# A change to a kernel

A Trainium2 kernel in raw Bass. Each change is traced through the code before it is run; then its result is given, and at the end why.

## The inputs

From the reference program:

~~~python
kernel_name = 'mk_adaln_attn_ffn_d1_seqx_r8_e46ab3'
~~~

The reference program's inputs, by name, type and shape:

~~~text
x: float32 [32, 32, 512]
itok_B_0_15: int32 [32]
L0_cond_weights: float32 [16, 32, 32]
L0_attn_wq: float32 [512, 4096]
L0_attn_wk: float32 [512, 1024]
L0_attn_wv: float32 [512, 1024]
L0_attn_wo: float32 [4096, 512]
L0_cond2_weights: float32 [16, 32, 32]
L0_ffn_qweight: float32 [512, 512]
L0_ffn_weight_scale: float32 []
L0_ffn_bias: float32 [512]
~~~

## The kernel

This version passes the check below. Parts that the changes do not touch are left out, as marked.

~~~python
from contextlib import ExitStack
import numpy as np
import concourse.bass as bass
from concourse import mybir
F32 = mybir.dt.float32
F32R = mybir.dt.float32r
BF16 = mybir.dt.bfloat16
I32 = mybir.dt.int32
ALU = mybir.AluOpType
ACT = mybir.ActivationFunctionType
AX_X = mybir.AxisListType.X
P = 128
BATCH, T, HID = 32, 32, 512
HEADS, KV, HD = 32, 8, 128
CONDS = 16
REP = HEADS // KV
ROWS = BATCH * T
TILES = ROWS // P
BPT = P // T
KC = HID // P
HALF = ROWS // 2
TPU = TILES // 2
BPU = HALF // T
ITEMS = 1 + REP
SCALE = 1.0 / float(np.sqrt(HD))
MASKED = -1.0e30
FP8_MAX = 448.0
EXP_BITS = 0x7F800000
HALF_BIT = 0x00400000
SHIFT = float(2 ** 20)
LEAST = 1.5 * 2.0 ** 14
C_COS, C_SIN, C_SVAL, C_CSEL, C_BLOCK, C_IDENT, C_TRI, C_ONE = 0, 32, 64, 68, 100, 104, 232, 360
C_WIDTH = C_ONE + P
V_LATE = 4
BY_POOL = (1, 3)
BIAS_ROWS = 33
ITEM_BANK = [0, 1, 2, 0, 1]
def constant_table():
# ... lines 39 to 47 left out
    emb = np.concatenate([freqs, freqs], axis=-1)
    sign = np.where(np.arange(HD) < HD // 2, -1.0, 1.0).astype(np.float32)
    part = np.arange(P)
    table = np.zeros((P, C_WIDTH), np.float32)
# ... lines 52 to 60 left out
def build(nc, x, itok, cond_w, wq, wk, wv, wo, cond2_w, qweight, w_scale, bias, consts, out):
    with ExitStack() as ctx:
        def sb(name, shape, dt=F32):
            return ctx.enter_context(nc.sbuf_tensor(name, shape, dt))
        def sem(name):
            return ctx.enter_context(nc.semaphore(name))
# ... lines 67 to 71 left out
        hT_hi = sb("hT_hi", [P, KC, ROWS], F32R)
        hT_lo = sb("hT_lo", [P, KC, ROWS], F32R)
        v_all = sb("v_all", [P, TILES, KV * HD])
        wq_hi = sb("wq_hi", [P, KC, REP * HD], F32R)
        wq_lo = sb("wq_lo", [P, KC, REP * HD], F32R)
        wk_hi = sb("wk_hi", [P, KC, HD], F32R)
        wk_lo = sb("wk_lo", [P, KC, HD], F32R)
        wo_hi = sb("wo_hi", [P, REP, HID], F32R)
        wo_lo = sb("wo_lo", [P, REP, HID], F32R)
        raw_q = sb("raw_q", [P, KC, REP * HD])
        raw_k = sb("raw_k", [P, KC, HD])
        raw_o = sb("raw_o", [P, REP, HID])
        o_hi = sb("o_hi", [P, TPU, REP * P], F32R)
        o_lo = sb("o_lo", [P, TPU, REP * P], F32R)
        q_rot = sb("q_rot", [P, REP, HALF])
        k_rot = sb("k_rot", [P, HALF])
        q_cos = [sb(f"q_cos{i}", [P, HALF]) for i in range(2)]
        q_swap = [sb(f"q_swap{i}", [P, HALF]) for i in range(2)]
        s_nat = sb("s_nat", [P, TPU * REP, T])
        s_exp = sb("s_exp", [P, TPU * REP, T])
        p_tr = sb("p_tr", [P, TPU * REP, T])
        s_max = sb("s_max", [P, TPU * REP])
        s_sum = sb("s_sum", [P, TPU * REP])
        s_rec = sb("s_rec", [P, TPU * REP])
        pb_hi = sb("pb_hi", [P, TPU * REP, BPT, T], F32R)
        pb_lo = sb("pb_lo", [P, TPU * REP, BPT, T], F32R)
        v_hi = sb("v_hi", [P, TPU, HD], F32R)
        v_lo = sb("v_lo", [P, TPU, HD], F32R)
        wbd2 = sb("wbd2", [P, TILES, BPT, T])
        tok_i = sb("tok_i", [P, BATCH], I32)
        tok_f = sb("tok_f", [P, BATCH])
        tok_eq = sb("tok_eq", [P, 4, BATCH])
        w8 = sb("w8", [P, KC, HID], BF16)
        wsc = sb("wsc", [P, 1])
        y_max = sb("y_max", [P, TILES])
        f_max = sb("f_max", [P, TILES])
        col = sb("col", [P, 12])
        row = sb("row", [1, 4])
        ones_r = sb("ones_r", [BIAS_ROWS, P], F32R)
        bank = [ctx.enter_context(nc.psum_tensor(f"bank{i}", [P, 512], F32)) for i in range(8)]
        q_ps = bank[0:3]
        s_ps = bank[3]
        o_ps = bank[4:6]
        w_ps = bank[6:8]
        sel_ps = [s_ps, o_ps[0]]
        dma_const, dma_x, dma_cond, dma_wv, dma_ffn = (sem(n) for n in ("dma_const", "dma_x0", "dma_cond", "dma_wv", "dma_ffn"))
        dma_x = [dma_x] + [sem(f"dma_x{i}") for i in range(1, TILES // 2)]
        dma_qk, dma_o, dma_out = sem("dma_qk"), sem("dma_o"), sem("dma_out")
        const_done, ones_zeroed, warm_done = sem("const_done"), sem("ones_zeroed"), sem("warm_done")
        tok_step, wc_step, sel_lhs, sel_lhs_pool = sem("tok_step"), sem("wc_step"), sem("sel_lhs"), sem("sel_lhs_pool")
        sel_mm, wbd_done = sem("sel_mm"), sem("wbd_done")
        h_mm, h_hi_done, h_lo_done = sem("h_mm"), sem("h_hi_done"), sem("h_lo_done")
        wv_hi_done, wv_lo_done, v_mm, v_copied = sem("wv_hi_done"), sem("wv_lo_done"), sem("v_mm"), sem("v_copied")
        w8_scaled, w8_step, wT_mm, wT_done = sem("w8_scaled"), sem("w8_step"), sem("wT_mm"), sem("wT_done")
        qk_hi_done, qk_lo_done, wo_hi_done, wo_lo_done = (sem(n) for n in ("qk_hi_done", "qk_lo_done", "wo_hi_done", "wo_lo_done"))
        proj_mm, swap_done, rope_mul, rope_done = sem("proj_mm"), sem("swap_done"), sem("rope_mul"), sem("rope_done")
        scores_mm, soft_step, exp_done = sem("scores_mm"), sem("soft_step"), sem("exp_done")
        p_hi_done, p_lo_done, v_hi_done, v_lo_done = (sem(n) for n in ("p_hi_done", "p_lo_done", "v_hi_done", "v_lo_done"))
        pv_mm, o_hi_done, o_lo_done, wo_mm, acc_done = (sem(n) for n in ("pv_mm", "o_hi_done", "o_lo_done", "wo_mm", "acc_done"))
        y_mm, y_copied, y_amax, tail_mm, tail_vec = (sem(n) for n in ("y_mm", "y_copied", "y_amax", "tail_mm", "tail_vec"))
        y_div_done, y_exp_done, y8_magic, y8_sum, y8_done = (
            sem(n) for n in ("y_div_done", "y_exp_done", "y8_magic", "y8_sum", "y8_done"))
        bias_step, bias_done, bias_hi_done = (sem(n) for n in ("bias_step", "bias_done", "bias_hi_done"))
        f_mm, f_amax, f_kept, f_step, f_div_done, f_clip, f_back, result, result_pool = (
            sem(n) for n in ("f_mm", "f_amax", "f_kept", "f_step", "f_div_done", "f_clip", "f_back", "result", "result_pool"))
        x_rows = x.rearrange("(j b) c h -> j (b c) h", b=BPT)
        out_rows = out.rearrange("(j b) c h -> j (b c) h", b=BPT)
        wq_v = wq.rearrange("(c p) n -> p c n", p=P)
        wk_v = wk.rearrange("(c p) n -> p c n", p=P)
# ... lines 141 to 166 left out
        f_div = lambda t: v_all[:, t, HID:2 * HID]
        f_keep = v_all[:, 0, 0:HID]
        by_t = lambda a: a.rearrange("p (b t) -> p b t", t=T)
        y_t = lambda t: (raw_q if t < TPU else raw_o)[:, t % TPU, :]
        y_sum = [flat(p_tr), flat(s_nat)]
        tmp_scaled = [s_nat[:].rearrange("p a t -> p (a t)"), s_exp[:].rearrange("p a t -> p (a t)")]
        tmp_sum = p_tr[:].rearrange("p a t -> p (a t)")
        def select_pair(eng, i):
            eq_b = tok_eq[:, :, 2 * i * BPT:2 * (i + 1) * BPT].unsqueeze(3).broadcast_to([P, 4, 2 * BPT, T])
            return eng.tensor_tensor(selector[i], eq_b, csel_b, ALU.mult)
        block = ctx.enter_context(nc.Block())
        @block.sync
        def _(sp):
            sp.dma_start(tok_i[:], itok.unsqueeze(0).broadcast_to([P, BATCH])).then_inc(dma_cond, 16)
            sp.dma_start(wcond[:, :, 0:T], cond_v).then_inc(dma_cond, 16)
            sp.dma_start(wcond[:, :, T:2 * T], cond2_v).then_inc(dma_cond, 16)
            sp.dma_start(cst[:], consts).then_inc(dma_const, 16)
            sp.dma_start(wsc[:], w_scale.broadcast_to([P, 1])).then_inc(dma_cond, 16)
            for t in range(0, TILES, 2):
                sp.dma_start(xacc[:, t:t + 2, :], x_rows[t:t + 2].rearrange("t p h -> p t h")).then_inc(dma_x[t // 2], 16)
                if t == 0:
                    sp.dma_start(raw_o[:], wv_v[:, :, 0:512]).then_inc(dma_wv, 16)
            sp.wait_ge(dma_wv, 16)
            sp.dma_start(raw_q[:], wv_v[:, :, 512:1024]).then_inc(dma_wv, 16)
            sp.dma_start(raw_k[:], wk_v[:, :, 0:HD]).then_inc(dma_qk, 16)
            sp.dma_start(q_rot[:], qw_v).then_inc(dma_ffn, 16)
            def load_weights(g):
                if isinstance(g, int) and g == 0:
                    sp.wait_ge(wv_lo_done, 2 * KC)
                else:
                    sp.wait_ge(qk_lo_done, g * ITEMS)
                    sp.dma_start(raw_k[:], wk_v[:, :, bass.ds(g * HD, HD)]).then_inc(dma_qk, 16)
                sp.dma_start(raw_q[:], wq_v[:, :, bass.ds(g * REP * HD, REP * HD)]).then_inc(dma_qk, 16)
                if not (isinstance(g, int) and g == 0):
                    sp.wait_ge(wo_lo_done, g * REP)
                sp.dma_start(raw_o[:], wo_v[:, bass.ds(g * REP, REP), :]).then_inc(dma_o, 16)
            load_weights(0)
            with sp.Fori(1, KV) as g:
                load_weights(g)
            sp.wait_ge(qk_lo_done, KV * ITEMS)
            sp.dma_start(bias_row, bias.unsqueeze(0).broadcast_to([BIAS_ROWS, HID])).then_inc(dma_ffn, 16)
            for t in range(TILES):
                if t in BY_POOL:
                    sp.wait_ge(result_pool, BY_POOL.index(t) + 1)
                else:
                    sp.wait_ge(result, t + 1 - sum(p < t for p in BY_POOL))
                sp.dma_start(out_rows[t], xacc[:, t, :]).then_inc(dma_out, 16)
            sp.wait_ge(dma_out, 16 * TILES)
        @block.gpsimd
        def _(pool):
            pool.memset(pb_hi[:].bitcast(F32), 0.0)
            pool.memset(pb_lo[:].bitcast(F32), 0.0).then_inc(const_done, 1)
            def qk_lo(g):
                for k in range(ITEMS):
                    pool.wait_ge(qk_hi_done, g * ITEMS + k + 1)
                    raw, hi, lo = ((raw_k[:], wk_hi[:], wk_lo[:]) if k == 0 else
                                   (w[:, :, (k - 1) * HD:k * HD] for w in (raw_q, wq_hi, wq_lo)))
                    pool.tensor_tensor(lo, raw, hi.bitcast(F32), ALU.subtract).then_inc(qk_lo_done, 1)
            def wo_lo_split(g, heads):
                for h in heads:
                    pool.wait_ge(wo_hi_done, g * REP + h + 1)
                    pool.tensor_tensor(wo_lo[:, h, :], raw_o[:, h, :], wo_hi[:, h, :].bitcast(F32),
                                       ALU.subtract).then_inc(wo_lo_done, 1)
            def v_low(g, r):
                u = 2 * g + r
                pool.wait_ge(v_hi_done, u + 1)
                pool.tensor_tensor(v_lo[:], v_all[:, r * TPU:(r + 1) * TPU, bass.ds(g * HD, HD)],
                                   v_hi[:].bitcast(F32), ALU.subtract).then_inc(v_lo_done, 1)
            def rope_add(g, r, k):
                n = 2 * ITEMS * g + ITEMS * r + k
                b = (ITEMS * r + k) % 2
                pool.wait_ge(rope_mul, n + 1)
                if not (isinstance(g, int) and 2 * g + r == 0):
                    pool.wait_ge(scores_mm, 2 * g + r)
                else:
                    pool.wait_ge(w8_step, 3 * KC)
                dst = k_rot[:] if k == 0 else q_rot[:, k - 1, :]
                pool.tensor_tensor(dst, q_cos[b][:], q_swap[b][:], ALU.add).then_inc(rope_done, 1)
            pool.wait_ge(tok_step, 2)
            for i in (1, 3):
                select_pair(pool, i).then_inc(sel_lhs_pool, 1)
            for c in range(2 * KC):
                raw, hi, lo = ((raw_o, wo_hi, wo_lo) if c < KC else (raw_q, o_hi, o_lo))
                pool.wait_ge(wv_hi_done, c + 1)
                pool.tensor_tensor(lo[:, c % KC, :], raw[:, c % KC, :], hi[:, c % KC, :].bitcast(F32),
                                   ALU.subtract).then_inc(wv_lo_done, 1)
            qk_lo(0)
            wo_lo_split(0, range(REP))
            def stage(cur, split_wo=None, split_qk=None):
                if split_wo is not None:
                    wo_lo_split(split_wo, range(0, 2))
                rope_add(*cur, 0)
                if split_wo is not None:
                    wo_lo_split(split_wo, range(2, 4))
                for k in range(1, ITEMS):
                    rope_add(*cur, k)
                if split_qk is not None:
                    qk_lo(split_qk)
                v_low(*cur)
            stage((0, 0))
            stage((0, 1), split_qk=1)
            with pool.Fori(1, KV - 1) as g:
                stage((g, 0))
                stage((g, 1), split_wo=g, split_qk=g + 1)
            stage((KV - 1, 0))
            stage((KV - 1, 1), split_wo=KV - 1)
            for i, t in enumerate(BY_POOL):
                pool.wait_ge(f_back, i + 1)
                pool.tensor_tensor(xacc[:, t, :], f_div(t), xacc[:, t, :], ALU.add).then_inc(result_pool, 1)
        @block.scalar
        def _(act):
            act.wait_ge(dma_cond, 64)
            act.activation(wc_part[0], wcond, ACT.Copy).then_inc(wc_step, 1)
            for i in (1, 2):
                act.wait_ge(wc_step, 2 * i)
                act.activation(wc_part[i], wc_rest, ACT.Copy).then_inc(wc_step, 1)
            act.wait_ge(dma_const, 16)
            act.activation(ident_bf[:], ident, ACT.Copy).then_inc(const_done, 1)
            act.activation(tri_bf[:], cst[:, C_TRI:C_TRI + P], ACT.Copy).then_inc(const_done, 1)
            act.activation(pos_bf[:], cst[:, C_IDENT:C_IDENT + T].unsqueeze(1).broadcast_to([P, TPU * REP, T]),
                           ACT.Copy).then_inc(const_done, 1)
            def h_high(t):
                act.wait_ge(h_mm, t + 1)
                act.activation(hT_hi[:, :, t * P:(t + 1) * P], q_ps[t % 3][:].rearrange("p (c r) -> p c r", c=KC),
                               ACT.Copy).then_inc(h_hi_done, 1)
            def wv_high(c):
                raw, hi = (raw_o, wo_hi) if c < KC else (raw_q, o_hi)
                act.wait_ge(dma_wv, 16 if c < KC else 32)
                act.activation(hi[:, c % KC, :], raw[:, c % KC, :], ACT.Copy).then_inc(wv_hi_done, 1)
            for c in range(KC):
                wv_high(c)
# ... lines 298 to 301 left out
            for c in range(KC):
                act.wait_ge(dma_ffn, 16)
                if c >= 2:
                    act.wait_ge(w8_step, 3 * (c - 1))
                act.activation(tmp_scaled[c % 2], q_rot[:, c, :], ACT.Copy, scale=SHIFT).then_inc(w8_scaled, 1)
            def qk_high(g, items):
                act.wait_ge(dma_qk, 32 * (g + 1))
                for k in items:
                    if not (isinstance(g, int) and g == 0):
                        act.wait_ge(proj_mm, 2 * ITEMS * g - ITEMS + k + 1)
                    raw, hi = ((raw_k[:], wk_hi[:]) if k == 0 else
                               (w[:, :, (k - 1) * HD:k * HD] for w in (raw_q, wq_hi)))
                    act.activation(hi, raw, ACT.Copy).then_inc(qk_hi_done, 1)
            def wo_high(g, heads):
                act.wait_ge(dma_o, 16 * (g + 1))
                if isinstance(g, int) and g == 0:
                    act.wait_ge(v_mm, TILES)
                else:
                    act.wait_ge(wo_mm, 2 * TPU * g)
                for h in heads:
                    act.activation(wo_hi[:, h, :], raw_o[:, h, :], ACT.Copy).then_inc(wo_hi_done, 1)
            def swap(g, r, k):
                n = 2 * ITEMS * g + ITEMS * r + k
                b = (ITEMS * r + k) % 2
                act.wait_ge(proj_mm, n + 1)
                if not (isinstance(g, int) and 2 * g + r == 0 and k < 2):
                    act.wait_ge(rope_done, n - 1)
                ps = q_ps[ITEM_BANK[k]]
                act.activation(q_swap[b][0:P // 2, :], ps[P // 2:P, :], ACT.Copy)
                act.activation(q_swap[b][P // 2:P, :], ps[0:P // 2, :], ACT.Copy).then_inc(swap_done, 1)
            def v_high(g, r):
                u = 2 * g + r
                if not (isinstance(g, int) and u == 0):
                    act.wait_ge(pv_mm, TPU * u)
                else:
                    act.wait_ge(v_copied, 2 * TILES)
                act.activation(v_hi[:], v_all[:, r * TPU:(r + 1) * TPU, bass.ds(g * HD, HD)],
                               ACT.Copy).then_inc(v_hi_done, 1)
            def exponent(g, r):
                u = 2 * g + r
                act.wait_ge(soft_step, 7 * u + 3)
                act.activation(s_exp[:], s_nat[:], ACT.Exp, scale=SCALE).then_inc(exp_done, 1)
            def p_high(g, r):
                u = 2 * g + r
                act.wait_ge(soft_step, 7 * u + 7)
                if isinstance(g, int) and u == 0:
                    act.wait_ge(const_done, 4)
                else:
                    act.wait_ge(pv_mm, TPU * u)
                for b in range(BPT):
                    s = slice(T * b, T * b + T)
                    act.activation(pb_hi[s, :, b, :], p_tr[s, :, :], ACT.Copy).then_inc(p_hi_done, 1)
            def o_high(g, r, j):
                u = 2 * g + r
                act.wait_ge(pv_mm, TPU * u + j + 1)
                if not (isinstance(g, int) and u == 0):
                    act.wait_ge(wo_mm, TPU * u - TPU + j + 1)
                elif j == 0:
                    act.wait_ge(v_mm, 2 * TILES)
                act.activation(o_hi[:, j, :], o_ps[j % 2][:], ACT.Copy).then_inc(o_hi_done, 1)
            qk_high(0, range(ITEMS))
            wo_high(0, range(REP))
            def stage(cur, last, split_wo=None, split_qk=None, early_scores=False):
                if split_wo is not None:
                    wo_high(split_wo, range(0, 2))
                swap(*cur, 0)
                if split_wo is not None:
                    wo_high(split_wo, range(2, 4))
                swap(*cur, 1)
                swap(*cur, 2)
                if last is not None:
                    o_high(*last, 0)
                swap(*cur, 3)
                if last is not None:
                    o_high(*last, 1)
                swap(*cur, 4)
                if split_qk is not None:
                    qk_high(split_qk, range(0, 2))
                if last is not None:
                    o_high(*last, 2)
                if split_qk is not None:
                    qk_high(split_qk, range(2, 4))
                if last is not None and not early_scores:
                    o_high(*last, 3)
                if split_qk is not None:
                    qk_high(split_qk, range(4, 5))
                if last is not None:
                    v_high(*cur)
                exponent(*cur)
                if early_scores:
                    o_high(*last, 3)
                p_high(*cur)
                if last is None:
                    v_high(*cur)
            stage((0, 0), None)
            stage((0, 1), (0, 0), split_qk=1)
            with act.Fori(1, KV - 1) as g:
                stage((g, 0), (g - 1, 1))
                stage((g, 1), (g, 0), split_wo=g, split_qk=g + 1)
            stage((KV - 1, 0), (KV - 2, 1))
            stage((KV - 1, 1), (KV - 1, 0), split_wo=KV - 1, early_scores=True)
            def y_copy(t):
                act.wait_ge(y_mm, t + 1)
                if t == 0:
                    act.wait_ge(qk_lo_done, KV * ITEMS)
                    act.wait_ge(wo_lo_done, KV * REP)
                if t >= TILES - 2:
                    act.wait_ge(y_amax, t + 1)
                act.activation(y_t(t), q_ps[t % 3][:], ACT.Copy).then_inc(y_copied, 1)
            last = (KV - 1, 1)
            for t in range(TPU - 1):
# ... lines 413 to 421 left out
            for h in range(2):
                act.wait_ge(wT_mm, h + 1)
                src = o_ps[h][:].bitcast(BF16).rearrange("p (a c o) -> p a c o", a=2, c=KC)
                for i in range(2):
                    dst = wT[i][:, :, 2 * h * P:2 * (h + 1) * P].rearrange("p c (a o) -> p a c o", a=2)
                    act.activation(dst, src[:, :, 2 * i:2 * (i + 1), :], ACT.Copy).then_inc(wT_done, 1)
            y_copy(TPU + 3)
            for t in range(TILES):
                if t == 0:
                    act.wait_ge(tail_vec, 4)
                act.activation(y_div(t), y_t(t), ACT.Copy, scale=col[:, 1:2]).then_inc(y_div_done, 1)
                if t == 1:
                    act.wait_ge(tail_vec, 5)
                if t > 0:
                    act.activation(y_exp(t), y_t(t), ACT.Copy, scale=col[:, 2:3]).then_inc(y_exp_done, 1)
                if t == 1:
                    act.wait_ge(bias_done, 1)
                    act.activation(bias_parts, bias_sc, ACT.Copy).then_inc(bias_hi_done, 1)
            act.wait_ge(f_amax, 1)
            act.activation(f_keep, bank[0][:], ACT.Copy).then_inc(f_kept, 1)
            act.wait_ge(tail_vec, 9)
            def f_divide(t):
                act.activation(f_div(t), f_keep if t == 0 else bank[t][:], ACT.Copy,
                               scale=col[:, 9:10]).then_inc(f_div_done, 1)
            for t in range(TILES):
                f_divide(t)
                b = {BY_POOL[0] + 2: BY_POOL[0], BY_POOL[1] + 1: BY_POOL[1]}.get(t)
                if b is not None:
                    act.wait_ge(f_clip, b + 1)
                    act.activation(f_div(b), f_div(b), ACT.Copy, scale=col[:, 7:8]).then_inc(f_back, 1)
        @block.tensor
        def _(pe):
            def raise_clock(count):
                for _ in range(count):
                    pe.matmul(bank[7][:], warm[:, 0:P], warm, start=True, stop=True)
            pe.wait_ge(warm_done, 1)
            raise_clock(14)
            for t in range(TILES):
                pe.wait_ge(sel_lhs_pool if t // 2 % 2 else sel_lhs, t // 4 + 1)
                for i in range(3):
                    if t == 0:
# ... lines 463 to 467 left out
                if t % TPU == TPU - 1:
                    mm.then_inc(sel_mm, 1)
            for t in range(TILES):
                pe.wait_ge(wbd_done, 1 if t < TPU else 3)
                pe.wait_ge(dma_x[t // 2], 16)
                if t >= 3:
                    pe.wait_ge(h_lo_done, t - 2)
                for c in range(KC):
                    mm = pe.matmul(q_ps[t % 3][:, c * P:(c + 1) * P], xacc[:, t, c * P:(c + 1) * P],
                                   wbd1[t // TPU][:, t % TPU, :, :], start=True, stop=True)
                mm.then_inc(h_mm, 1)
            def three_pass(dst, pairs, first_wait=None):
                n = len(pairs)
                for i, ((l_hi, l_lo), (r_hi, r_lo)) in enumerate(pairs):
                    pe.matmul(dst, l_hi, r_hi, start=(i == 0), stop=False)
                    pe.matmul(dst, l_hi, r_lo, start=False, stop=False)
                    mm = pe.matmul(dst, l_lo, r_hi, start=False, stop=(i == n - 1))
                return mm
            def values(i):
                n, t = divmod(i, TILES)
                hi, lo = (wo_hi, wo_lo) if n == 0 else (o_hi, o_lo)
                if t == 0:
                    pe.wait_ge(wv_lo_done, KC * (n + 1))
                pe.wait_ge(h_lo_done, t + 1)
                if i >= 2:
                    pe.wait_ge(v_copied, i - 1)
                rows = slice(t * P, (t + 1) * P)
                three_pass(w_ps[i % 2][:], [((hT_hi[:, c, rows], hT_lo[:, c, rows]), (hi[:, c, :], lo[:, c, :]))
                                            for c in range(KC)]).then_inc(v_mm, 1)
            for i in range(2 * TILES - V_LATE):
                values(i)
            def project(g, r, items):
                u = 2 * g + r
                zero = isinstance(g, int) and u == 0
                rows = slice(r * HALF, (r + 1) * HALF)
                for k in items:
                    n = 2 * ITEMS * g + ITEMS * r + k
                    if r == 0:
                        pe.wait_ge(qk_lo_done, g * ITEMS + k + 1)
                    if not zero:
                        pe.wait_ge(rope_mul, n - 2 if k in (0, 1) else (n - 4 if k == 2 else n - 2))
                    elif k >= 3:
                        pe.wait_ge(rope_mul, n - 2)
                    w = (wk_hi, wk_lo) if k == 0 else (wq_hi, wq_lo)
                    cols = slice(0, HD) if k == 0 else slice((k - 1) * HD, k * HD)
                    three_pass(q_ps[ITEM_BANK[k]][:],
                               [((w[0][:, c, cols], w[1][:, c, cols]), (hT_hi[:, c, rows], hT_lo[:, c, rows]))
                                for c in range(KC)]).then_inc(proj_mm, 1)
            def scores(g, r):
                u = 2 * g + r
                if not (isinstance(g, int) and u == 0):
                    pe.wait_ge(soft_step, 7 * u - 6)
                else:
                    pe.wait_ge(const_done, 4)
                pe.matmul(s_ps[:], tri_bf[:], pos_bf[:], start=True, stop=False, skip_group_check=True)
                pe.wait_ge(rope_done, ITEMS * (u + 1))
                for j in range(TPU):
                    for b in range(BPT):
                        cols = slice((j * BPT + b) * T, (j * BPT + b + 1) * T)
                        mm = pe.matmul(s_ps[T * b:T * (b + 1), j * P:(j + 1) * P], k_rot[:, cols], q_rot[:, :, cols],
                                       start=False, stop=True, skip_group_check=True)
                mm.then_inc(scores_mm, 1)
            def attend(g, r, j):
                u = 2 * g + r
                if j == 0:
                    pe.wait_ge(p_lo_done, BPT * (u + 1))
                    pe.wait_ge(v_lo_done, u + 1)
                if not (isinstance(g, int) and u == 0 and j < 2):
                    pe.wait_ge(o_lo_done, TPU * u + j - 1)
                heads = slice(j * REP, (j + 1) * REP)
                three_pass(o_ps[j % 2][:], [((v_hi[:, j, :], v_lo[:, j, :]),
                                             (pb_hi[:, heads, :, :], pb_lo[:, heads, :, :]))]).then_inc(pv_mm, 1)
            def project_out(g, r, j):
                u = 2 * g + r
                if j == 0:
                    pe.wait_ge(wo_lo_done, REP * (g + 1))
                pe.wait_ge(o_lo_done, TPU * u + j + 1)
                if not (isinstance(g, int) and u == 0 and j < 2):
                    pe.wait_ge(acc_done, TPU * u + j - 1)
                elif j == 0:
                    pe.wait_ge(v_copied, 2 * TILES)
                three_pass(w_ps[j % 2][:],
                           [((o_hi[:, j, h * P:(h + 1) * P], o_lo[:, j, h * P:(h + 1) * P]),
                             (wo_hi[:, h, :], wo_lo[:, h, :])) for h in range(REP)]).then_inc(wo_mm, 1)
            def stage(cur, last, late_values=((), ()), early_scores=False):
                project(*cur, range(ITEMS - 1 if last else ITEMS))
                for i in late_values[0]:
                    values(i)
                if last is not None:
                    attend(*last, 0)
                    attend(*last, 1)
                    project(*cur, range(ITEMS - 1, ITEMS))
                    for j in range(2):
                        project_out(*last, j)
                        attend(*last, j + 2)
                        if early_scores and j == 0:
                            scores(*cur)
                if not early_scores:
                    scores(*cur)
                if last is not None:
                    project_out(*last, 2)
                    project_out(*last, 3)
                for i in late_values[1]:
                    values(i)
# ... lines 572 to 577 left out
            stage((KV - 1, 0), (KV - 2, 1))
            stage((KV - 1, 1), (KV - 1, 0), early_scores=True)
            def mix2(t):
                pe.wait_ge(acc_done, TPU * 2 * (KV - 1) + t + 1)
                if t == 0:
                    pe.wait_ge(rope_mul, 2 * ITEMS * KV)
                if t >= 3:
                    pe.wait_ge(y_copied, t - 2)
                for c in range(KC):
                    mm = pe.matmul(q_ps[t % 3][:, c * P:(c + 1) * P], xacc[:, t, c * P:(c + 1) * P],
                                   wbd2[:, t, :, :], start=True, stop=True)
                mm.then_inc(y_mm, 1)
            last = (KV - 1, 1)
            for t in range(TPU - 1):
# ... lines 592 to 607 left out
            for c in range(KC):
# ... lines 609 to 612 left out
                if c % 2:
                    mm.then_inc(wT_mm, 1)
            def spread_max(n):
                ps = s_ps if n == 0 else q_ps[0]
                pe.wait_ge(tail_vec, 5 * n + 1)
                if n == 1:
                    pe.wait_ge(f_kept, 1)
                pe.transpose(ps[0:1, 0:P], col[:, 4 * n:4 * n + 1], ident).then_inc(tail_mm, 1)
                pe.wait_ge(tail_vec, 5 * n + 2)
                pe.matmul(ps[:, P:P + 1], cst[0:1, C_ONE:C_ONE + P], row[0:1, n:n + 1],
                          start=True, stop=True).then_inc(tail_mm, 1)
            spread_max(0)
            for t in range(TILES):
                if t == 0:
# ... lines 627 to 630 left out
                    pe.wait_ge(bias_done, 2)
                    pe.matmul(bank[t][:], ones_r[:], bias_parts, start=False, stop=True).then_inc(f_mm, 1)
                else:
                    pe.matmul(bank[t][:], ones_r[:], bias_parts, start=True, stop=False)
                    pe.wait_ge(y8_done, t + 1)
                    for c in range(KC):
                        mm = pe.matmul(bank[t][:], y8[:, t, c * P:(c + 1) * P], wT[c // 2][:, c % 2, :], start=False,
                                       stop=(c == KC - 1))
                    mm.then_inc(f_mm, 1)
            spread_max(1)
        @block.vector
        def _(dve):
# ... lines 643 to 654 left out
            dve.wait_ge(wc_step, 1)
            dve.tensor_tensor(wc_rest, wcond, wc_part[0], ALU.subtract).then_inc(wc_step, 1)
            dve.wait_ge(tok_step, 2)
            select_pair(dve, 0).then_inc(sel_lhs, 1)
            dve.wait_ge(wc_step, 3)
            dve.tensor_tensor(wc_rest, wc_rest, wc_part[1], ALU.subtract).then_inc(wc_step, 1)
            select_pair(dve, 2).then_inc(sel_lhs, 1)
            for half in range(2):
                dve.wait_ge(sel_mm, half + 1)
                picked = sel_ps[half][:, 0:TPU * 64].rearrange("p (t w d) -> p t w d", w=2, d=T)
                for w, dst in enumerate((wbd1[half], wbd2[:, half * TPU:(half + 1) * TPU])):
                    dve.tensor_tensor(dst, picked[:, :, w, :].unsqueeze(2).broadcast_to([P, TPU, BPT, T]), block_b,
                                      ALU.mult).then_inc(wbd_done, 1)
            def h_low(t):
                dve.wait_ge(h_hi_done, t + 1)
                cols = slice(t * P, (t + 1) * P)
                dve.tensor_tensor(hT_lo[:, :, cols], q_ps[t % 3][:].rearrange("p (c r) -> p c r", c=KC),
                                  hT_hi[:, :, cols].bitcast(F32), ALU.subtract).then_inc(h_lo_done, 1)
            for t in range(TILES):
                h_low(t)
            def round_e4m3(dst, scaled, plain, total, done, n):
                dve.tensor_scalar(scaled.bitcast(I32), scaled.bitcast(I32), EXP_BITS, HALF_BIT,
                                  ALU.bitwise_and, ALU.bitwise_or).then_inc(done, 1)
                dve.wait_ge(done, 3 * n + 1)
                dve.scalar_tensor_tensor(out=total, in0=scaled, scalar=LEAST, in1=plain, op0=ALU.max,
                                         op1=ALU.add).then_inc(done, 1)
                dve.wait_ge(done, 3 * n + 2)
                dve.scalar_tensor_tensor(out=dst, in0=scaled, scalar=LEAST, in1=total, op0=ALU.max,
                                         op1=ALU.subtract).then_inc(done, 1)
            def v_copy(i):
                n, t = divmod(i, TILES)
                dve.wait_ge(v_mm, i + 1)
                dve.tensor_copy(v_all[:, t, n * 512:(n + 1) * 512], w_ps[i % 2][:]).then_inc(v_copied, 1)
            for i in range(2 * TILES - V_LATE):
                v_copy(i)
# ... lines 690 to 693 left out
            def rope(g, r, k):
                n = 2 * ITEMS * g + ITEMS * r + k
                b = (ITEMS * r + k) % 2
                dve.wait_ge(swap_done, n + 1)
                if not (isinstance(g, int) and 2 * g + r == 0 and k < 2):
                    dve.wait_ge(rope_done, n - 1)
                dve.tensor_tensor(by_t(q_swap[b][:]), by_t(q_swap[b][:]), sin_b, ALU.mult)
                dve.tensor_tensor(by_t(q_cos[b][:]), by_t(q_ps[ITEM_BANK[k]][:]), cos_b,
                                  ALU.mult).then_inc(rope_mul, 1)
            def soft(g, r, step):
# ... lines 704 to 711 left out
                    op = dve.tensor_reduce(s_max[:], s_nat[:], AX_X, ALU.max)
                elif step == 2:
                    op = dve.tensor_tensor(s_nat[:], s_nat[:], s_max[:].unsqueeze(2).broadcast_to([P, TPU * REP, T]),
                                           ALU.subtract)
                elif step == 3:
                    dve.wait_ge(exp_done, u + 1)
                    op = dve.tensor_reduce(s_sum[:], s_exp[:], AX_X, ALU.add)
                elif step == 4:
                    op = dve.reciprocal(s_rec[:], s_sum[:])
                elif step == 5:
                    op = dve.tensor_tensor(s_nat[:], s_exp[:], s_rec[:].unsqueeze(2).broadcast_to([P, TPU * REP, T]),
                                           ALU.mult)
                elif step == 6:
                    if not (isinstance(g, int) and u == 0):
                        dve.wait_ge(p_hi_done, BPT * u)
                    op = dve.transpose(p_tr[:].rearrange("p a t -> p (a t)"), s_nat[:].rearrange("p a t -> p (a t)"))
                op.then_inc(soft_step, 1)
            def p_low(g, r):
                u = 2 * g + r
                for b in range(BPT):
                    s = slice(T * b, T * b + T)
                    dve.wait_ge(p_hi_done, BPT * u + b + 1)
                    if b == 0 and not (isinstance(g, int) and u == 0):
                        dve.wait_ge(pv_mm, TPU * u)
                    dve.tensor_tensor(pb_lo[s, :, b, :], p_tr[s, :, :], pb_hi[s, :, b, :].bitcast(F32),
                                      ALU.subtract).then_inc(p_lo_done, 1)
            def o_low(g, r, j):
                u = 2 * g + r
                dve.wait_ge(o_hi_done, TPU * u + j + 1)
                dve.tensor_tensor(o_lo[:, j, :], o_ps[j % 2][:], o_hi[:, j, :].bitcast(F32),
                                  ALU.subtract).then_inc(o_lo_done, 1)
            def accumulate(g, r, j):
                u = 2 * g + r
                tile = r * TPU + j
                dve.wait_ge(wo_mm, TPU * u + j + 1)
                if not (isinstance(g, int) and g == 0):
                    dve.wait_ge(acc_done, TPU * u - TPU)
                dve.tensor_tensor(xacc[:, tile, :], xacc[:, tile, :], w_ps[j % 2][:], ALU.add).then_inc(acc_done, 1)
            def stage(cur, last, late_values=((), ()), early_scores=False):
                for k in range(3):
                    rope(*cur, k)
                if last is not None:
                    o_low(*last, 0)
                rope(*cur, 3)
                if last is not None:
                    o_low(*last, 1)
                rope(*cur, 4)
                for i in late_values[0]:
                    v_copy(i)
                if last is not None:
                    accumulate(*last, 0)
                    o_low(*last, 2)
                    if not early_scores:
                        accumulate(*last, 1)
                        o_low(*last, 3)
                for step in range(3):
                    soft(*cur, step)
                if last is not None:
                    accumulate(*last, 1 if early_scores else 2)
                soft(*cur, 3)
                if early_scores:
                    o_low(*last, 3)
                for step in range(4, 7):
                    soft(*cur, step)
                if early_scores:
                    accumulate(*last, 2)
                    p_low(*cur)
                    accumulate(*last, 3)
                    return
                if last is not None:
                    accumulate(*last, 3)
                for i in late_values[1]:
                    v_copy(i)
                p_low(*cur)
            late = range(2 * TILES - V_LATE, 2 * TILES)
            stage((0, 0), None, (late[:V_LATE // 2], late[V_LATE // 2:]))
# ... lines 788 to 793 left out
            def y_largest(t):
                late = t >= TILES - 2
                dve.wait_ge(y_mm if late else y_copied, t + 1)
                dve.tensor_reduce(y_max[:, t:t + 1], q_ps[t % 3][:] if late else y_t(t), AX_X, ALU.max,
                                  apply_absolute_value=True).then_inc(y_amax, 1)
            last = (KV - 1, 1)
            y_largest(0)
# ... lines 801 to 815 left out
            def spread_largest(n, per_tile, ready):
                ps = s_ps if n == 0 else q_ps[0]
                dve.wait_ge(ready, TILES)
                dve.tensor_reduce(col[:, 4 * n:4 * n + 1], per_tile[:], AX_X, ALU.max).then_inc(tail_vec, 1)
                dve.wait_ge(tail_mm, 2 * n + 1)
                dve.tensor_reduce(row[0:1, n:n + 1], ps[0:1, 0:P], AX_X, ALU.max).then_inc(tail_vec, 1)
                dve.wait_ge(tail_mm, 2 * n + 2)
                return ps[:, P:P + 1]
# ... lines 824 to 829 left out
            def magic(t):
                if t > 0:
                    dve.wait_ge(y_exp_done, t)
                else:
                    dve.wait_ge(bias_step, 1)
                dve.tensor_scalar(y_exp(t).bitcast(I32), y_exp(t).bitcast(I32), EXP_BITS, HALF_BIT,
                                  ALU.bitwise_and, ALU.bitwise_or).then_inc(y8_magic, 1)
            def f_largest(t):
                dve.wait_ge(f_mm, t + 1)
                dve.tensor_reduce(f_max[:, t:t + 1], bank[t][:], AX_X, ALU.max,
                                  apply_absolute_value=True).then_inc(f_amax, 1)
            dve.tensor_scalar(y_exp(0), y_t(0), col[:, 1:2], SHIFT, ALU.mult, ALU.mult).then_inc(bias_step, 1)
            dve.tensor_scalar(col[:, 8:9], col[:, 3:4], wsc[:, 0:1], None, ALU.mult).then_inc(bias_step, 1)
# ... lines 843 to 845 left out
            for t in range(TILES):
# ... lines 847 to 857 left out
                dve.scalar_tensor_tensor(out=y8[:, t, :], in0=y_exp(t), scalar=LEAST, in1=y_sum[t % 2], op0=ALU.max,
                                         op1=ALU.subtract).then_inc(y8_done, 1)
                if t == 0:
                    dve.tensor_scalar(col[:, 5:6], col[:, 8:9], 1.0 / FP8_MAX, None, ALU.mult).then_inc(bias_step, 1)
# ... lines 862 to 864 left out
                    dve.tensor_tensor(bias_parts[low], bias_sc[low], bias_parts[low].bitcast(F32),
                                      ALU.subtract).then_inc(bias_done, 1)
                if t >= 2:
                    f_largest(t - 2)
# ... lines 869 to 876 left out
            def clip(t):
                dve.wait_ge(f_div_done, t + 1)
                dve.tensor_scalar(f_div(t), f_div(t), FP8_MAX, -FP8_MAX, ALU.min, ALU.max).then_inc(f_clip, 1)
            def add_back(t):
                dve.wait_ge(f_clip, t + 1)
                dve.scalar_tensor_tensor(out=xacc[:, t, :], in0=f_div(t), scalar=col[:, 7:8], in1=xacc[:, t, :],
                                         op0=ALU.mult, op1=ALU.add).then_inc(result, 1)
# ... lines 884 to 897 left out
_INS = ["x", "itok_B_0_15", "L0_cond_weights", "L0_attn_wq", "L0_attn_wk", "L0_attn_wv", "L0_attn_wo",
        "L0_cond2_weights", "L0_ffn_qweight", "L0_ffn_weight_scale", "L0_ffn_bias"]
def kernel(**inputs):
# ... lines 901 to 910 left out
    for name, a in arrays.items():
        args.append(nc.dram_tensor(name, a.shape, mybir.dt.from_np(a.dtype), kind="ExternalInput").ap())
    out = nc.dram_tensor("out_0", (BATCH, T, HID), F32, kind="ExternalOutput").ap()
# ... lines 914 to 917 left out
~~~

## The check

Each version is built for the chip and then run in the instruction-level simulator with its race detector on. The run must end, and the outputs must be finite and agree with the reference within bounds. A version can fail by a data race, a semaphore race, a deadlock, NaN or inf, wrong values, a read of memory that it has not written, or a refusal by the build. The simulator fills memory that was never written with NaN and refuses most reads of bytes that still belong to an earlier tile.

## Change 1, to the kernel above

~~~diff
--- before.py
+++ after.py
@@ -93,9 +93,8 @@
         s_max = sb("s_max", [P, TPU * REP])
         s_sum = sb("s_sum", [P, TPU * REP])
         s_rec = sb("s_rec", [P, TPU * REP])
-        pb_hi = sb("pb_hi", [P, TPU * REP, BPT, T], F32R)
-        pb_lo = sb("pb_lo", [P, TPU * REP, BPT, T], F32R)
-        v_hi = sb("v_hi", [P, TPU, HD], F32R)
+        p_st = [sb(f"p_st{i}", [P, TPU * REP, 2, T], F32R) for i in range(2)]
+        v_st = [sb(f"v_st{i}", [P, TPU, HD], F32R) for i in range(2)]
         v_lo = sb("v_lo", [P, TPU, HD], F32R)
         wbd2 = sb("wbd2", [P, TILES, BPT, T])
         tok_i = sb("tok_i", [P, BATCH], I32)
@@ -214,8 +213,8 @@
             sp.wait_ge(dma_out, 16 * TILES)
         @block.gpsimd
         def _(pool):
-            pool.memset(pb_hi[:].bitcast(F32), 0.0)
-            pool.memset(pb_lo[:].bitcast(F32), 0.0).then_inc(const_done, 1)
+            pool.memset(p_st[0][:].bitcast(F32), 0.0)
+            pool.memset(p_st[1][:].bitcast(F32), 0.0).then_inc(const_done, 1)
             def qk_lo(g):
                 for k in range(ITEMS):
                     pool.wait_ge(qk_hi_done, g * ITEMS + k + 1)
@@ -230,8 +229,11 @@
             def v_low(g, r):
                 u = 2 * g + r
                 pool.wait_ge(v_hi_done, u + 1)
-                pool.tensor_tensor(v_lo[:], v_all[:, r * TPU:(r + 1) * TPU, bass.ds(g * HD, HD)],
-                                   v_hi[:].bitcast(F32), ALU.subtract).then_inc(v_lo_done, 1)
+                for i in range(2):
+                    own = slice(64 * i, 64 * (i + 1))
+                    pool.tensor_tensor(v_lo[own], v_all[own, r * TPU:(r + 1) * TPU, bass.ds(g * HD, HD)],
+                                       v_st[i][own].bitcast(F32), ALU.subtract).then_inc(v_lo_done, 1)
+                pool.wait_ge(v_lo_done, 2 * (u + 1))
             def rope_add(g, r, k):
                 n = 2 * ITEMS * g + ITEMS * r + k
                 b = (ITEMS * r + k) % 2
@@ -335,8 +337,12 @@
                     act.wait_ge(pv_mm, TPU * u)
                 else:
                     act.wait_ge(v_copied, 2 * TILES)
-                act.activation(v_hi[:], v_all[:, r * TPU:(r + 1) * TPU, bass.ds(g * HD, HD)],
-                               ACT.Copy).then_inc(v_hi_done, 1)
+                for i in range(2):
+                    for half in range(2):
+                        op = act.activation(v_st[i][64 * half:64 * (half + 1)],
+                                            v_all[64 * i:64 * (i + 1), r * TPU:(r + 1) * TPU, bass.ds(g * HD, HD)],
+                                            ACT.Copy)
+                op.then_inc(v_hi_done, 1)
             def exponent(g, r):
                 u = 2 * g + r
                 act.wait_ge(soft_step, 7 * u + 3)
@@ -350,7 +356,7 @@
                     act.wait_ge(pv_mm, TPU * u)
                 for b in range(BPT):
                     s = slice(T * b, T * b + T)
-                    act.activation(pb_hi[s, :, b, :], p_tr[s, :, :], ACT.Copy).then_inc(p_hi_done, 1)
+                    act.activation(p_st[b // 2][s, :, b % 2, :], p_tr[s, :, :], ACT.Copy).then_inc(p_hi_done, 1)
             def o_high(g, r, j):
                 u = 2 * g + r
                 act.wait_ge(pv_mm, TPU * u + j + 1)
@@ -531,12 +537,17 @@
                 u = 2 * g + r
                 if j == 0:
                     pe.wait_ge(p_lo_done, BPT * (u + 1))
-                    pe.wait_ge(v_lo_done, u + 1)
+                    pe.wait_ge(v_lo_done, 2 * (u + 1))
                 if not (isinstance(g, int) and u == 0 and j < 2):
                     pe.wait_ge(o_lo_done, TPU * u + j - 1)
                 heads = slice(j * REP, (j + 1) * REP)
-                three_pass(o_ps[j % 2][:], [((v_hi[:, j, :], v_lo[:, j, :]),
-                                             (pb_hi[:, heads, :, :], pb_lo[:, heads, :, :]))]).then_inc(pv_mm, 1)
+                dst = o_ps[j % 2][:].rearrange("p (h b t) -> p h b t", h=REP, b=BPT)
+                for i in range(2):
+                    own = slice(64 * i, 64 * (i + 1))
+                    pair = dst[:, :, 2 * i:2 * (i + 1), :]
+                    pe.matmul(pair, v_st[i][:, j, :], p_st[i][:, heads, :, :], start=True, stop=False)
+                    mm = pe.matmul(pair, v_lo[own, j, :], p_st[i][own, heads, :, :], start=False, stop=True)
+                mm.then_inc(pv_mm, 1)
             def project_out(g, r, j):
                 u = 2 * g + r
                 if j == 0:
@@ -733,8 +744,9 @@
                     dve.wait_ge(p_hi_done, BPT * u + b + 1)
                     if b == 0 and not (isinstance(g, int) and u == 0):
                         dve.wait_ge(pv_mm, TPU * u)
-                    dve.tensor_tensor(pb_lo[s, :, b, :], p_tr[s, :, :], pb_hi[s, :, b, :].bitcast(F32),
-                                      ALU.subtract).then_inc(p_lo_done, 1)
+                    other = (b + 2) % 4
+                    dve.tensor_tensor(p_st[b // 2][T * other:T * other + T, :, b % 2, :], p_tr[s, :, :],
+                                      p_st[b // 2][s, :, b % 2, :].bitcast(F32), ALU.subtract).then_inc(p_lo_done, 1)
             def o_low(g, r, j):
                 u = 2 * g + r
                 dve.wait_ge(o_hi_done, TPU * u + j + 1)
~~~

### Trace

1. The diff, hunk by hunk.
- Allocation: `pb_hi`, `pb_lo` and `v_hi` go. `p_st[0..1]` of `[128, 16, 2, 32]` and `v_st[0..1]` of `[128, 4, 128]` arrive, all F32R.
- Pool: the two memsets now clear `p_st[0]` and `p_st[1]`, with one `const_done` increment.
- `v_low`: two 64-partition subtracts, two `v_lo_done` increments per u, then a self-wait at 2(u+1).
- `v_high`: four 64-partition copies, one `v_hi_done` increment on the last.
- `p_high`: destination `p_st[b // 2][s, :, b % 2, :]`.
- `attend`: waits `v_lo_done` at 2(u+1); four matmuls replace three, on half the columns of `o_ps[j % 2]`, with one `pv_mm` increment.
- `p_low`: output moves to quadrant `(b + 2) % 4`.

2. Space. The old buffers took 8192 + 8192 + 2048 = 18432 bytes per partition. The new ones take 2 × 4096 + 2 × 2048 = 12288. Usage falls.

3. Placement of p, for every b.
- b=0: hi in `p_st[0]` partitions 0-31 slot 0, lo in 64-95 slot 0.
- b=1: hi in `p_st[0]` 32-63 slot 1, lo in 96-127 slot 1.
- b=2: hi in `p_st[1]` 64-95 slot 0, lo in 0-31 slot 0.
- b=3: hi in `p_st[1]` 96-127 slot 1, lo in 32-63 slot 1.

No two targets overlap. The cells left over, such as `p_st[0]` partitions 0-31 slot 1, are only ever written by the memset, so they stay zero.

4. Placement of v. `v_st[i]` halves 0 and 1 both receive `v_all` rows 64i to 64i+63. For i=0 the K=128 matmul pairs partitions 0-63 (v_hi rows 0-63) with p_hi of b=0,1, and partitions 64-127 (again rows 0-63) with p_lo of b=0,1. Partition 64 carries row 0 of v and row 0 of p_lo, so they match. For i=1, partitions 64-127 pair v_hi rows 64-127 with p_hi of b=2,3, and partitions 0-63 pair the same rows with p_lo: partition 0 is row 64 on both sides. The result is v_hi·(p_hi + p_lo).

5. The third product. `v_lo[own, j, :]` times `p_st[i][own, heads, :, :]` uses partitions 64i to 64i+63. In `p_st[i]` those hold hi or zero, never lo. `v_lo[own]` is `v_all[own]` minus `v_st[i][own]`, and `v_st[i][own]` is half i, holding rows 64i onward of `v_all`, the same rows. All three terms of the old three-pass product are present exactly once.

6. Output columns. `dst` views a bank as h=4, b=4, t=32. `pair` covers b=2i and 2i+1: 4 × 2 × 32 = 256 columns at h·128 + b·32 + t. The moving operand runs over 4 heads, 2 slots, 32 t in the same order, so slot 0 lands on b=2i and slot 1 on b=2i+1. The full bank has the old layout, and `o_high` and `o_low` read it unchanged.

7. Does the second `start=True` in one bank destroy the first pair's sum? The Trainium skill's PSUM page says that the flag clears the written bits over the bank and not the data, and that trouble arises only when the earlier group still has a matmul to add. For i=0 the `stop=True` matmul is issued before i=1 begins, and nothing is added to its columns later. Both groups cover all 128 partitions. The sums survive.

8. Do the K=64 matmuls create a row-tile conflict in the bank? The order is rows 0-127, rows 0-63, rows 0-127, rows 64-127. The two half-height tiles of one `attend` are separated by a full-height matmul that shares rows with each, and the TensorE page states that matmuls start and complete in program order. After the last one, the next matmul is full height: in `stage`, another `attend` on the other bank, or `project_out`, `project` or `scores`. No two disjoint row tiles are adjacent. Start partitions 0 and 64 are tile positions, and stationary and moving operands start alike.

9. First use and zeros. The memset of `p_st[1]` carries the increment; each Q7 core handles its own partitions and takes instructions in order, so that completion also covers `p_st[0]`. ACT's `p_high` at u=0 waits `const_done` 4 (one Pool plus three ACT). DVE's lo writes wait `p_hi_done`, which comes after that wait, so they too follow the memset, in their new quadrants included.

10. Reuse of `p_st`. At u=1 ACT waits `pv_mm` 4 before rewriting hi, and DVE waits `pv_mm` 4 at b=0 before rewriting lo. The fourth `pv_mm` increment of u=0 sits on the last matmul of j=3, and matmuls complete in order, so every read of either stack is over. At u=15 both wait 60. Within one u, DVE b=0 writes `p_st[0]` 64-95 slot 0 while ACT b=2 may write `p_st[1]` 64-95 slot 0: different tensors. ACT's overwrite of hi follows DVE's read because PE had waited `p_lo_done` 4(u+1).

11. v ordering. Four ACT copies, increment on the last; the PSUM page calls the ScalarE queue strict FIFO, and the copies are independent, so `v_hi_done` u+1 covers all four. Pool waits on it. PE waits `v_lo_done` 2(u+1): 2 at u=0, 16 at u=7, 32 at u=15. Two increments per u give exactly those totals, so no smaller set of increments can pass the wait. PE's read of both halves of `v_st` is ordered through Pool's wait. Could the two subtracts, on cores 0-3 and 4-7, finish out of order? The self-wait at 2(u+1) holds Pool until both land, and PE needs both. It follows the instructions that satisfy it, so it cannot hang. At u+1 ACT waits `pv_mm` 4(u+1), after PE's wait for Pool's reads, which closes the rewrite of `v_st` and `v_lo`.

12. Legality. In `p_low`, in0 and in1 both start at 32b, so the different-quadrant hang on the VectorE page does not apply; only the output starts elsewhere, and that page's model tracks output quadrants separately. ACT's 64-partition move from 64 to 0 has the form of `swap`. Pool touches SBUF only. F32R producers are ACT, DVE and Pool writes with F32R outputs, and the memsets keep the bitcast.

13. Old names. No printed line still uses `pb_hi`, `pb_lo` or `v_hi`. The alias lines 141 to 166 are left out, so this rests on the printed lines.

14. Weighing. No fault was found. The riskiest access is DVE's lo write into the other quadrant of a stack that PE reads; `dve.wait_ge(pv_mm, TPU * u)` and PE's `p_lo_done` wait close it. Next is the second `start=True` in the bank, closed by the finished first group. The forecast is a pass, with residual doubt in the unseen aliases.

Verdict before the run: it passes the check (chance of passing: 88 in 100).

### Result

The version failed with a data race.

~~~text
PsumBankConflict: PSUM bank conflict (core 0): PE WRITE(bank4) and the earlier PE WRITE(bank4) both use PSUM bank 4, partitions 0-31, and nothing orders them: the earlier instruction is PE instruction #461 and engine PE is only synchronized with PE instructions through #423. PSUM collision: two Tensor Engine matmuls from different row tiles (stationary operands at SBUF partitions 0 and 64, tiling mode 64x128) write the same PSUM bank quadrant (partitions 0-127 and 0-127) without ordering. The PE array runs different row tiles of one tiling mode concurrently; on trn2 this is NRT error 1004 (PSUM_COLLISION) at 4 or more fp32 columns per matmul and silently wrong sums at 1-2 columns.
Prior Instruction I-1504 :  PE Matmult out=[dt.float32@bank4_set:[[512, 128], [128, 4], [1, 64]]] in=[dt.float32r@p_st0_set:[[1024, 64], [1, 256]], dt.float32r@v_lo_set:[[512, 64], [1, 128]]] start_tensor_calc=False stop_tensor_calc=True tile_size=(64, 128) tile_position=(0, 0) 
Current Instruction I-1506 :  PE Matmult out=[dt.float32@bank4_set+64:[[512, 128], [128, 4], [1, 64]]] in=[dt.float32r@p_st1_set+65536:[[1024, 64], [1, 256]], dt.float32r@v_lo_set+32768:[[512, 64], [1, 128]]] start_tensor_calc=False stop_tensor_calc=True tile_size=(64, 128) tile_position=(64, 0)  update:S[pv_mm]++1
~~~

## Trying a fix

The message sets I-1504, `v_lo` and `p_st0` at partition 0, tile position (0, 0), against I-1506, `v_lo` and `p_st1` at partition 64, tile position (64, 0). Both have tile size (64, 128) and write bank4, that is `o_ps[0]`; I-1506 carries the `pv_mm` increment. They are the two `v_lo[own, j, :]` matmuls of one `attend`, set off by that changed line. Step 8 took the full-height matmul between them and program order as enough, but neither is a completion wait, and disjoint columns do not help. One repair is to complete the first before the second starts. A counted wait inside `attend` does so without new data or alias risk. Reuse of a bank by a later `attend` is already ordered by `o_lo_done`; no other printed K=64 pair exists.

~~~diff
--- before.py
+++ after.py
@@ -117,4 +117,5 @@
         dma_x = [dma_x] + [sem(f"dma_x{i}") for i in range(1, TILES // 2)]
         dma_qk, dma_o, dma_out = sem("dma_qk"), sem("dma_o"), sem("dma_out")
+        half_mm = sem("half_mm")
         const_done, ones_zeroed, warm_done = sem("const_done"), sem("ones_zeroed"), sem("warm_done")
         tok_step, wc_step, sel_lhs, sel_lhs_pool = sem("tok_step"), sem("wc_step"), sem("sel_lhs"), sem("sel_lhs_pool")
@@ -547,5 +548,9 @@
                     pair = dst[:, :, 2 * i:2 * (i + 1), :]
                     pe.matmul(pair, v_st[i][:, j, :], p_st[i][:, heads, :, :], start=True, stop=False)
+                    if i == 1:
+                        pe.wait_ge(half_mm, TPU * u + j + 1)
                     mm = pe.matmul(pair, v_lo[own, j, :], p_st[i][own, heads, :, :], start=False, stop=True)
+                    if i == 0:
+                        mm.then_inc(half_mm, 1)
                 mm.then_inc(pv_mm, 1)
             def project_out(g, r, j):
~~~

The first half-height matmul now raises `half_mm`, and the second waits for `TPU * u + j + 1`, exactly the total at that point, ending at 64. The increment precedes its wait on PE, so it cannot hang, and the next increment follows that wait. No buffer or other count changes. The remaining risk is a second fault hidden so far, in the Pool subtract from partition 64 or in values, since the run stopped inside `attend`. A pass is likely. Chance of passing: 86 in 100.

The patched version failed with a data race.

~~~text
RaceCondition: Serialization hazard (Pool instruction with Q7 core 4 reading SBUF partitions 64-79 then Pool instruction with Q7 core 0 reading SBUF partitions 64-79): the earlier instruction is Pool instruction #43 and engine Pool is only synchronized with Pool instructions through #36 when the current instruction issues; two Q7 cores both reading, or both writing, the same 16 SBUF partitions at the same time can corrupt data and hang the Pool engine (seen on trn2 hardware). Make the Pool engine wait for the earlier instruction's completion before it issues the current one.
Earlier instruction:
I-200 :  PL TensorTensor wait:S[qk_hi_done]>=10 out=[dt.float32r@wq_lo_set+384:[[2048, 128], [512, 4], [1, 128]]] in=[dt.float32@raw_q_set+384:[[2048, 128], [512, 4], [1, 128]], dt.float32@wq_hi_set+384:[[2048, 128], [512, 4], [1, 128]]] op=AluOpType.subtract  update:S[qk_lo_done]++1
[cut]
~~~

### A second try, on top of the first

The PSUM message is gone; the try shows a second fault that the first had hidden. I-200 is the last `qk_lo(1)` subtract: its wait is 10, its output is `wq_lo` from column 384, and its operands start at partition 0, so core 4 serves partitions 64-79. The current instruction is cut; the printed order makes it likely the second subtract of `v_low(0, 1)`, whose `own` starts at 64, so core 0 serves 64-79. Changed `v_low` waits only `v_hi_done` first, and ACT raises that without waiting for this subtract; its self-wait stands after both. Later stages have the same slip behind `rope_add`. Every earlier full-height Pool instruction must be complete before the shifted subtract, in every stage. Completion of the unshifted first subtract supplies that, since each core works in order and all eight signal.

~~~diff
--- before.py
+++ after.py
@@ -235,5 +235,5 @@
                     pool.tensor_tensor(v_lo[own], v_all[own, r * TPU:(r + 1) * TPU, bass.ds(g * HD, HD)],
                                        v_st[i][own].bitcast(F32), ALU.subtract).then_inc(v_lo_done, 1)
-                pool.wait_ge(v_lo_done, 2 * (u + 1))
+                    pool.wait_ge(v_lo_done, 2 * u + i + 1)
             def rope_add(g, r, k):
                 n = 2 * ITEMS * g + ITEMS * r + k
~~~

Pool now waits at 2u+1 after the first subtract and 2u+2 after the second. Each follows the increment that meets it, so it cannot hang, and the PE totals are unchanged. The first subtract starts at partition 0, where cores match the earlier full-height work; the second starts with all of it done, and the last wait still protects what follows. The remaining doubt is whether the completion counts for idle cores, and values not yet compared. Chance of passing: 87 in 100.

The patched version passed the check.

The pass confirms that the `half_mm` wait clears the bank conflict and the wait inside the `v_low` loop clears the Pool hazard; the patched version was not run on a chip. The patch cures both and keeps the change whole. In `stage((0, 0))` the order against the adds already stood: `p_high` precedes `v_high` there, so `v_hi_done` follows `rope_done` 5.

## Why change 1 failed

The deciding rule is in the message and on the Trainium skill's PSUM page: software must synchronise different row tiles that write one bank. Operands 128 partitions deep protected these lines before.

For Pool, consecutive instructions are no barrier between Q7 cores, by the GPSIMD page; operands all starting at partition 0 kept one core per partition group.

On a chip the PSUM page reports error 1004 for unordered row tiles. Whether the full-height matmul issued between this pair keeps them apart in time is not settled, and not run.

The trace in hindsight. Step 8 went wrong. It found the exact pair, then closed it with "No two disjoint row tiles are adjacent" and with matmuls that "start and complete in program order". A full-height matmul in between was taken as ordering, where a wait was needed.

Step 11 is also false where it gives the subtracts to cores 0-3 and 4-7. Cores are counted from the operand's start partition, so both 64-partition subtracts run on cores 0-3. Its conclusion that PE and Pool wait for both halves survives. It overlooked Pool's earlier full-height work, in which cores 4-7 serve partitions 64-127: `qk_lo` in the stages that have `split_qk`, `rope_add` in the later stages with r = 0. The wait that the patched version puts between the subtracts closes both cases, and the wait after the second still protects the full-height work that follows. Step 14 ranked the wrong accesses as riskiest.

To carry over. When a change slices operands to fewer partitions at different starts, check two things. Two matmuls from different row tiles of one tiling mode that write one PSUM bank quadrant need a wait or an explicit drain between them; do not accept program order or an intervening full-height matmul as that ordering. A Pool instruction with a shifted start can put other Q7 cores on partitions that earlier Pool work uses.
